# A change to a kernel

A Trainium2 kernel in raw Bass. Each change is traced through the code before it is run; then its result is given, and at the end why.

## The inputs

From the reference program:

~~~python
kernel_name = 'mk_prb_d1_jaxref_r8_9a9192'
~~~

The reference program's inputs, by name, type and shape:

~~~text
L0_attn_x: float32 [8, 1024, 128]
L0_attn_Wq: float32 [16, 128]
L0_attn_bq: float32 [16]
L0_attn_Wk: float32 [16, 128]
L0_attn_bk: float32 [16]
L0_attn_Wv: float32 [128, 128]
L0_attn_bv: float32 [128]
L0_attn_gamma: float32 [1]
L0_ffn_norm_weight: float32 [128]
L0_ffn_router_weight: float32 [16, 128]
L0_ffn_router_bias: float32 [16]
L0_ffn_fc1_weight: float32 [12, 512, 128]
L0_ffn_fc1_bias: float32 [12, 512]
L0_ffn_fc2_weight: float32 [12, 128, 512]
L0_ffn_fc2_bias: float32 [12, 128]
L0_ffn_constant_vectors: float32 [2, 128]
~~~

## The kernel

This version passes the check below. Parts that the changes do not touch are left out, as marked.

~~~python
from contextlib import ExitStack
import concourse.bass as bass
from concourse import mybir
F32 = mybir.dt.float32
BF16 = mybir.dt.bfloat16
I32 = mybir.dt.int32
ALU = mybir.AluOpType
ACT = mybir.ActivationFunctionType
AX = mybir.AxisListType
P = 128
B, M, C = 8, 1024, 128
T = B * M
NT = T // P
TB = M // P
H, DV, DQ = 8, 16, 2
HG = 4
NHG = H // HG
GT = 4
LAGS = 6
GW = GT * P
HALF = 512
QP = H * DQ
KROW = 64
HP = 32
PROWS = KROW + 3 * QP
NPROD = 3 * 3 * DQ
NROW = NPROD + 1
TILE = 64
ONES = TILE - 2
DIRS = 16
E, E_MLP, FFN = 16, 12, 512
FC = FFN // P
CAP = T * 2 // E
SLOTS = E_MLP * CAP
ST = CAP // P
SKIP = float(1 << 20)
BELOW = 1e30
EPS = 1e-5
SLOPE = 0.2
BH = 3
SCATTERS = ((0, 1, 2), (3, 4, 5), (6, 7))
GATHERS = ((0, 1), (2, 3), (4, 5), (6,), (7,))
NQ = M // HALF
PAIRS = HG // 2
NPB = NHG * NQ
UP = TB * PAIRS
NUB = NPB * UP
RING = 3
AHEAD = 2
BUFS = 4
GB = 2
EVAC = 4
TURN = 6
DENOM = 12
FINISH = 13
C_ID, C_TRI, C_KDIR, C_PDIR, C_RDIR, C_BO = 0, 128, 256, 384, 512, 640
C_DESC, C_SCALE, NCONST = 672, 688, 689
def constants():
    import math
    import numpy as np
    c = np.zeros((P, NCONST), np.float32)
    c[:, C_ID:C_ID + P] = np.eye(P)
    c[:, C_TRI:C_TRI + P] = -np.tril(np.ones((P, P)))
    step = 2 * math.pi / DIRS
    for j in range(DIRS):
        u = np.array([math.cos(j * step), math.sin(j * step)])
        before = np.array([math.cos((j - 1) * step), math.sin((j - 1) * step)])
        after = np.array([math.cos((j + 1) * step), math.sin((j + 1) * step)])
        p = np.array([-before[1], before[0]])
        r = np.array([-after[1], after[0]])
        p, r = p / (p @ u), r / (r @ u)
        for h in range(H):
            for d in range(DQ):
                row, col = d * H + h, h * DIRS + j
                c[KROW + row, C_KDIR + col] = u[d]
                c[row, C_PDIR + col] = p[d]
                c[row, C_RDIR + col] = r[d]
            c[h * DIRS + j, C_BO + h] = 1.0
    c[:, C_DESC:C_DESC + E] = E - np.arange(E)
    c[:, C_SCALE] = 1.0
    c[KROW:, C_SCALE] = 1.0 / math.sqrt(DQ)
    return c
def build(nc, x, consts, w_qk, b_qk, w_vr, b_v, r_b, n_w, n_w_row, w1t, b1, w2t, b2, cvec, gamma, out):
    parts_dram = nc.dram_tensor("parts_dram", [2, NROW * H, T], BF16, kind="Internal").ap()
    disp = nc.dram_tensor("disp", [SLOTS, C], F32, kind="Internal").ap()
    eout = nc.dram_tensor("eout", [SLOTS, C], F32, kind="Internal").ap()
    with ExitStack() as ctx:
        def sb(name, shape, dt=F32):
            return ctx.enter_context(nc.sbuf_tensor(name, shape, dt))
        def sem(name):
            return ctx.enter_context(nc.semaphore(name))
        y = sb("y", [P, NT, C])
        xn2 = sb("xn2", [P, NT, C])
        va = sb("va", [P, NT, H, DV + 1])
        cst = sb("cst", [P, NCONST])
# ... lines 96 to 111 left out
        y_scale, y_bias = s6, s4
        xs = sb("xs", [P, 2, GT, C])
        parts = sb("parts", [P, 2, 3, GW], BF16)
        hat1 = sb("hat1", [P, GW], BF16)
# ... lines 116 to 126 left out
        ot = sb("ot", [P, 2, HALF])
        rg = sb("rg", [P, GT, HG])
        att = sb("att", [P, 2, GT, HG, DV])
        rowones = sb("rowones", [1, M], BF16)
        ef = pr[:].rearrange("p k g m -> p (k g m)").rearrange("p (a m) -> p a m", m=M)
# ... lines 132 to 134 left out
        idx = sb("idx", [P, 2, NT], I32)
        idxs = sb("idxs", [P, 2, TB], I32)
        co = sb("co", [P, 5, NT])
        pflat = parts[:].rearrange("p u k m -> p (u k m)").bitcast(F32)
        rt = [ef[:, k, :] for k in range(2 * HG)]
# ... lines 140 to 143 left out
        small = rt[7].rearrange("p (k t) -> p k t", t=NT)
        top, total, inv, total2 = (small[:, k, :] for k in range(4))
        second = total2
        gate, rank, at, keep, tmp = (small[:, k:k + 2, :] for k in (4, 6, 8, 10, 12))
        rank_b = small[:, 14, :].bitcast(BF16).rearrange("p (k t) -> p k t", k=2)
        hs, dt_, yo = ef[:, 0:4, :], ef[:, 4, :], ef[:, 7, :]
        dd = [xs[:].rearrange("p u t c -> p (u t c)"), ef[:, 5, :]]
        b2s = pflat[:, 0:2 * C].rearrange("p (u c) -> p u c", c=C)
        g1 = xs[:].rearrange("p u (t k) c -> p u t k c", k=2)
        ps = ctx.enter_context(nc.psum_tensor("ps", [P, 8, HALF], F32))
        ps_t, ps_qk, ps_v, ps_p = ps[:, 0, :], ps[:, 1, :], ps[:, 2:4, :], ps[:, 6:8, :]
# ... lines 155 to 158 left out
        names = ("x_in0 x_in1 x_in2 x_in3 x_in4 x_in5 x_in6 x_in7 w_in zero_in const_rdy bns stat_d stat_a stat_rdy "
                 "xn_rdy tr_rdy xnt_rdy qk_rdy proj_rdy "
                 "v_rdy y_upd hi_rdy rem_rdy mid_rdy lo_rdy xn2_rdy v_evac lg_rdy parts_out0 parts_out1 dir_rdy ext_rdy "
                 "kmax_rdy bok_rdy hat1_rdy hat_rdy u_rdy ub_rdy shift_rdy shift_out0 shift_out1 "
                 "qz_init weighted gate_rdy row_step route max_rdy off_rdy reset_rdy r_exp cnt_rdy pos_rdy ztile init_rdy kz_init "
                 "ld0 ld1 vp_rdy s1 relu s2 exps pv acc_evac o_rdy rg_rdy att_rdy y_att "
                 "scat staged pool_step carry "
                 "ed0 ed1 etr edt fc1 gel fc2 yo_rdy yo_out gath0 gath1 comb final").split()
        S = {n: sem(n) for n in names}
        block = ctx.enter_context(nc.Block())
        DV1 = DV + 1
        NLOAD = 16 * 3 * HG
        GS = 2 * NT
        def wait_done(engine, name, count):
            if not (isinstance(count, int) and count <= 0):
                engine.wait_ge(S[name], count)
        def groups(engine, step, meanwhile={}):
            def locate(b, u):
                def at(lag):
                    before, v = (lag - u + 1) // 2, (u - lag) % 2
                    if isinstance(b, int) and not 0 <= 2 * b + u - lag < 2 * B:
                        return None
                    return b - before, v, 2 * (b - before) + v
                return at
            for n in range(LAGS):
                step(locate(n // 2, n % 2))
# ... lines 185 to 191 left out
        ONE = 1
        FROM_ONE = ("gel", "yo_rdy", "yo_out")
        CO0 = 2
        def unit_of(i):
            p, n = divmod(i, UP)
            return p, p // NQ % NHG, p % NQ, n // PAIRS, n % PAIRS
        def pass_at(b, hg, qh):
            return (b * NHG + hg) * NQ + qh
        @block.sync
        def _(sp):
            for b in range(B):
                sp.dma_start(y[:, bass.ts(b, TB), :],
                             x[bass.ts(b, M), :].rearrange("(t p) c -> p t c", p=P)).then_inc(S[f"x_in{b}"], 16)
            sp.wait_ge(S["init_rdy"], 1)
            sp.wait_ge(S["ztile"], 1)
# ... lines 207 to 211 left out
            for e in range(E_MLP):
                sp.dma_start(disp[e * CAP:(e + 1) * CAP, :].rearrange("(p j) c -> p (j c)", p=P),
                             ef[:, 3, :]).then_inc(S["zero_in"], 16)
            def store_parts(at):
                if at(0):
                    b, u, n = at(0)
                    cols = bass.ds(b * M + u * GW, GW)
                    sp.wait_ge(S["lo_rdy"], n + 1)
                    sp.dma_start(parts_dram[0, 0:NPROD * H, cols].rearrange("(i p) t -> p i t", i=3),
# ... lines 221 to 225 left out
                if at(5):
                    b, u, n = at(5)
                    if u == 1:
                        sp.wait_ge(S["shift_rdy"], b + 1)
                        for v in range(2):
                            sp.dma_start(parts_dram[0, NPROD * H:NROW * H, bass.ds(b * M + v * GW, GW)],
                                         shift[HP * v:HP * v + H, :]).then_inc(S[f"shift_out{v}"], 16)
            groups(sp, store_parts)
# ... lines 234 to 237 left out
            def load_operands(b, hg):
                if b > 0:
                    sp.wait_ge(S["s2"], UP * (pass_at(b - 1, hg, NQ - 1) + 1))
                for g in range(HG):
                    h = hg * HG + g
                    tok = bass.ts(b, M)
                    krows = parts_dram[1, :, tok].rearrange("(r h) t -> h r t", h=H)[h]
                    qrows = parts_dram[0, :, tok].rearrange("(r h) t -> h r t", h=H)[h]
                    r = TILE * (g // PAIRS) + NPROD * (g % PAIRS)
                    o = TILE * (g // PAIRS) + ONES + g % PAIRS
                    sp.dma_start(kz[r:r + NPROD, hg, g % PAIRS, :], krows[0:NPROD, :]).then_inc(S[f"ld{hg}"], 16)
                    sp.dma_start(q2[r:r + NPROD, hg, :], qrows[0:NPROD, :]).then_inc(S[f"ld{hg}"], 16)
                    sp.dma_start(q2[o:o + 1, hg, :], qrows[NPROD:NROW, :]).then_inc(S[f"ld{hg}"], 16)
            def store_sequence(s):
                sp.wait_ge(S["comb"], CO0 + TB // GB * (s + 1))
                sp.sem_inc(S["carry"], 1)
                sp.wait_ge(S["y_att"], NPB * (s + 1))
                sp.dma_start(out[bass.ts(s, M), :].rearrange("(t p) c -> p t c", p=P),
                             y[:, bass.ts(s, TB), :]).then_inc(S["final"], 16)
            for b in range(BH):
                for hg in range(NHG):
                    load_operands(b, hg)
            load_operands(BH, 0)
            sp.wait_ge(S["scat"], 16 * GS)
            def load_expert(e, u):
                for dst, src in ((w1[:, (2 * u) * FFN:(2 * u + 1) * FFN], w1t[bass.ds(e, 1), :, :].rearrange("a p f -> p (a f)")),
                                 (w1[:, (2 * u + 1) * FFN:(2 * u + 2) * FFN], w2t[bass.ds(e, 1), :, :].rearrange("a p f -> p (a f)")),
                                 (b1s[:, u, :], b1[bass.ds(e, 1), :, :].rearrange("a p f -> p (a f)")),
                                 (b2s[:, u, :], b2[bass.ds(e, 1), :].partition_broadcast(P)),
                                 (dd[u], disp[bass.ds(e * CAP, CAP), :].rearrange("(p j) c -> p (j c)", p=P))):
                    sp.dma_start(dst, src).then_inc(S[f"ed{u}"], 16)
            def store_expert(e):
                sp.wait_ge(S["yo_rdy"], ONE + e + 1)
                sp.dma_start(eout[bass.ds(e * CAP, CAP), :].rearrange("(p j) c -> p (j c)", p=P),
                             yo).then_inc(S["yo_out"], 16)
            load_expert(0, 0)
            sp.wait_ge(S["pv"], BH * NPB * TB)
            load_expert(1, 1)
            with sp.Fori(0, E_MLP // 2 - 1) as k:
                for u in range(2):
                    store_expert(2 * k + u)
                    load_expert(2 * k + u + 2, u)
            for u in range(2):
                store_expert(E_MLP - 2 + u)
            load_operands(BH, 1)
            for k in range(1, B - BH):
                for hg in range(NHG):
                    load_operands(k + BH, hg)
                for s in GATHERS[k - 1]:
                    store_sequence(s)
            for s in GATHERS[B - BH - 1]:
                store_sequence(s)
            sp.wait_ge(S["final"], 16 * B)
        @block.gpsimd
        def _(pool):
            pool.memset(onesb[:], 1.0)
            pool.memset(ef[:, 3, :], 0.0).then_inc(S["ztile"], 1)
            pool.memset(rowones[:], -1.0)
            pool.memset(va[:, :, :, DV:DV1], 1.0)
            pool.memset(vp[:], 0.0).then_inc(S["init_rdy"], 1)
            pool.memset(kz[:].rearrange("p a e m -> p (a e m)").bitcast(F32), 0.0)
            pool.memset(q2[:].rearrange("p a m -> p (a m)").bitcast(F32), 0.0).then_inc(S["qz_init"], 1)
            def prologue(at):
                if at(1):
                    b, u, n = at(1)
                    pool.wait_ge(S["hi_rdy"], n + 1)
                    wait_done(pool, "lo_rdy", n - 1)
                    pool.tensor_tensor(rem[0:PROWS, u, :], v32[0:PROWS, u, :], parts[0:PROWS, u, 0, :],
                                       ALU.subtract).then_inc(S["rem_rdy"], 1)
                if at(1):
                    b, u, n = at(1)
                    pool.wait_ge(S["mid_rdy"], n + 1)
                    pool.tensor_tensor(parts[0:PROWS, u, 2, :], rem[0:PROWS, u, :], parts[0:PROWS, u, 1, :],
                                       ALU.subtract).then_inc(S["lo_rdy"], 1)
            groups(pool, prologue)
            pool.wait_ge(S["zero_in"], 16 * E_MLP)
            restarts = reset.rearrange("p (e t) -> p e t", t=NT)
            pool.memset(restarts[:, :, 1:NT], 1.0)
            pool.memset(restarts[:, :, 0:1], 0.0).then_inc(S["reset_rdy"], 1)
            pool.wait_ge(S["v_evac"], 2 * B)
            pool.wait_ge(S["y_upd"], 2 * B)
            pool.wait_ge(S["xn2_rdy"], 2 * B)
            pool.wait_ge(S["zero_in"], 16 * E_MLP)
            def value_rows(b, hg):
                if b > 0:
                    pool.wait_ge(S["pv"], TB * (pass_at(b - 1, hg, NQ - 1) + 1))
                pool.tensor_copy(vp[:, hg, :, :, 0:DV1],
                                 va[:, bass.ts(b, TB), hg * HG:(hg + 1) * HG, :]).then_inc(S["vp_rdy"], 1)
            def add_attention(p):
                b, hg, qh = p // NPB, p // NQ % NHG, p % NQ
                pool.wait_ge(S["att_rdy"], p + 1)
                ys = y[:, bass.ds(b * TB + qh * GT, GT), hg * HG * DV:(hg + 1) * HG * DV]
                pool.tensor_tensor(ys, ys, att[:, p % 2, :, :, :].rearrange("p t g d -> p t (g d)"),
                                   ALU.add).then_inc(S["y_att"], 1)
            def stage(s, count):
                pool.tensor_copy(idxs[:], idx[:, :, bass.ds(s * TB, TB)]).then_inc(S["staged"], 1)
                pool.wait_ge(S["staged"], count)
                pool.sem_inc(S["carry"], 1)
            def scatter(s):
                pool.tensor_copy(xs[:].rearrange("p u t c -> p (u t) c"), xn2[:, bass.ds(s * TB, TB), :])
                stage(s, s + 1)
                for t in range(TB):
                    for k in range(2):
                        pool.indirect_dma_start(
                            out=disp, out_offset=bass.IndirectOffsetOnAxis(ap=idxs[:, k, t:t + 1], axis=0),
                            in_=xs[:, t // GT, t % GT, :], in_offset=None,
                            bounds_check=SLOTS - 1, oob_is_err=False).then_inc(S["scat"], 16)
                pool.wait_ge(S["scat"], 16 * 2 * TB * (s + 1))
            def gather(s):
                stage(s, B + s + 1)
                def fetch(i):
                    pool.wait_ge(S["comb"], TB // GB * s + i + 1)
                    pool.sem_inc(S["carry"], 1)
                    for t in range(GB):
                        for c in range(2):
                            pool.indirect_dma_start(
                                out=g1[:, i % 2, t, c, :], out_offset=None, in_=eout,
                                in_offset=bass.IndirectOffsetOnAxis(ap=idxs[:, c, GB * i + t:GB * i + t + 1], axis=0),
                                bounds_check=SLOTS - 1, oob_is_err=False).then_inc(S[f"gath{i % 2}"], 16)
                def combine(i):
                    g = g1[:, i % 2, :, :, :]
                    tiles = bass.ds(s * TB + GB * i, GB)
                    yt = y[:, tiles, :]
                    pool.wait_ge(S[f"gath{i % 2}"], 32 * GB * (TB // GB // 2 * s + i // 2 + 1))
                    pool.sem_inc(S["carry"], 1)
                    for c in range(2):
                        last = pool.tensor_tensor(g[:, :, c, :], g[:, :, c, :],
                                                  co[:, c, tiles].unsqueeze(2).broadcast_to([P, GB, C]), ALU.mult)
                    last.then_inc(S["weighted"], 1)
                    for c in range(2):
                        pool.wait_ge(S["weighted"], 2 * (TB // GB * s + i) + 1 + c)
                        pool.sem_inc(S["carry"], 1)
                        pool.tensor_tensor(yt, yt, g[:, :, c, :], ALU.add).then_inc(S["comb" if c else "weighted"], 1)
                for i in range(TB // GB):
                    fetch(i)
                    if i > 0:
                        combine(i - 1)
                combine(TB // GB - 1)
            def sequence(b, move, which, last):
                value_rows(b, 1)
                move(which[0])
                add_attention(pass_at(b, 0, 0))
                for s in which[1:]:
                    move(s)
                if not last:
                    value_rows(b + 1, 0)
                if move is gather:
                    pool.wait_ge(S["comb"], CO0 + TB // GB * (which[-1] + 1))
                for q in range(1, NPB):
                    add_attention(pass_at(b, 0, 0) + q)
            value_rows(0, 0)
            count = 0
            def link(ins):
                nonlocal count
                count += 1
                ins.then_inc(S["row_step"], 1)
                pool.wait_ge(S["row_step"], count)
            pool.wait_ge(S["gate_rdy"], 1)
            link(pool.tensor_scalar(tmp, rank, float(E_MLP), None, ALU.is_le))
            link(pool.tensor_tensor(keep, keep, tmp, ALU.mult))
            link(pool.tensor_tensor(co[:, 0:2, :], gate, keep, ALU.mult))
            link(pool.tensor_scalar(tmp, rank, -float(CAP), None, ALU.mult))
            link(pool.tensor_tensor(at, at, tmp, ALU.add))
            link(pool.tensor_scalar(tmp, keep, -SKIP, SKIP + SLOTS, ALU.mult, ALU.add))
            link(pool.tensor_tensor(at, at, tmp, ALU.add))
            link(pool.tensor_copy(idx[:], at))
            for n in range(3):
                link(pool.tensor_scalar(tmp, rank, float(E - 1 - n), None, ALU.is_equal))
                link(pool.tensor_tensor(tmp, tmp, gate, ALU.mult))
                link(pool.tensor_tensor(co[:, 2 + n, :], tmp[:, 0, :], tmp[:, 1, :], ALU.add))
            pool.sem_inc(S["route"], 1)
            for b in range(BH):
                sequence(b, scatter, SCATTERS[b], b == BH - 1)
            value_rows(BH, 0)
            with pool.Fori(0, B) as b:
                tiles = bass.ds(b * TB, TB)
                pool.wait_ge(S["scat"], 16 * GS)
                xb, yb = xn2[:, tiles, :], y[:, tiles, :]
                for k in range(3):
                    weight = co[:, 2 + k, tiles].unsqueeze(2).broadcast_to([P, TB, C])
                    what = xb if k == 0 else cv[:, k - 1, :].unsqueeze(1).broadcast_to([P, TB, C])
                    pool.tensor_tensor(xb, what, weight, ALU.mult).then_inc(S["pool_step"], 1)
                    pool.wait_ge(S["pool_step"], 7 * b + 2 * k + 1)
                    pool.sem_inc(S["carry"], 1)
                    pool.tensor_tensor(yb, yb, xb, ALU.add).then_inc(S["pool_step"], 1)
                    pool.wait_ge(S["pool_step"], 7 * b + 2 * k + 2)
                    pool.sem_inc(S["carry"], 1)
                pool.tensor_tensor(yb, yb, bvg[:].unsqueeze(1).broadcast_to([P, TB, C]), ALU.add
                                   ).then_inc(S["pool_step"], 1)
            pool.wait_ge(S["yo_out"], ONE + 16 * E_MLP)
            for k in range(B - BH):
                sequence(k + BH, gather, GATHERS[k], k == B - BH - 1)
        @block.scalar
        def _(act):
            for dst, src in ((cst[:], consts), (wqk[:], w_qk), (bqk[0:PROWS, :], b_qk), (wvr[:], w_vr),
                             (bvg[:], b_v.partition_broadcast(P)), (rb[:], r_b.partition_broadcast(P)), (nw[:], n_w),
                             (nwr[:], n_w_row.partition_broadcast(P)), (gam[:], gamma.partition_broadcast(P)),
                             (cv[:], cvec.partition_broadcast(P))):
                act.dma_start(dst, src).then_inc(S["w_in"], 16)
            act.wait_ge(S["stat_d"], 1)
            act.activation(rstd, s4, ACT.Sqrt).then_inc(S["stat_a"], 1)
            act.wait_ge(S["stat_d"], 2)
            act.activation(r2, s5, ACT.Sqrt).then_inc(S["stat_a"], 1)
            act.wait_ge(S["init_rdy"], 1)
            act.wait_ge(S["const_rdy"], 4)
            def prologue(at):
                if at(3):
                    b, u, n = at(3)
                    act.wait_ge(S["dir_rdy"], n + 1)
                    wait_done(act, "hat_rdy", n)
                    act.activation(hat1[:], ps_p[:, 0, :], ACT.Relu).then_inc(S["hat1_rdy"], 1)
                if at(6):
                    b, u, n = at(6)
                    if u == 1:
                        act.wait_ge(S["u_rdy"], n + 1)
                        wait_done(act, "shift_rdy", b)
                        act.copy(ub[:], ps_u).then_inc(S["ub_rdy"], 1)
                if at(1):
                    b, u, n = at(1)
                    act.wait_ge(S["qk_rdy"], n + 1)
                    wait_done(act, "rem_rdy", n - 1)
                    act.activation(v32[0:PROWS, u, :], ps_qk[0:PROWS, :], ACT.Identity, bias=bqk[0:PROWS, 0:1],
                                   scale=cst[0:PROWS, C_SCALE:C_SCALE + 1]).then_inc(S["v_rdy"], 1)
                    act.wait_ge(S["v_rdy"], n + 1)
                    wait_done(act, f"parts_out{u}", 64 * b)
                    wait_done(act, "dir_rdy", n - 1)
                    act.copy(parts[0:PROWS, u, 0, :], v32[0:PROWS, u, :]).then_inc(S["hi_rdy"], 1)
                    act.wait_ge(S["proj_rdy"], n + 1)
                    for half in range(2):
                        last = act.mul(va[:, bass.ds(b * TB + u * GT + 2 * half, 2), :, 0:DV],
                                       ps_v[:, half, :].rearrange("p (t c) -> p t c", t=2)[:, :, 0:C]
                                       .rearrange("p t (h d) -> p t h d", h=H), gam[:, 0:1])
                    last.then_inc(S["v_evac"], 1)
                if at(0):
                    b, u, n = at(0)
                    act.wait_ge(S["tr_rdy"], n + 1)
                    wait_done(act, "proj_rdy", n - 1)
                    act.copy(xnt[:, u, :], ps_t).then_inc(S["xnt_rdy"], 1)
                    for t in range(GT):
                        tt = bass.ds(b * TB + u * GT + t, 1)
                        yt = y[:, tt, :].rearrange("p a c -> p (a c)")
                        last = act.activation(yt, yt, ACT.Identity, scale=y_scale[:, tt], bias=y_bias[:, tt])
                    last.then_inc(S["y_upd"], 1)
                if at(1):
# ... lines 482 to 484 left out
            def expert_exponentials():
                act.wait_ge(S["off_rdy"], 1)
                act.activation(gate[:, 1, :], inv, ACT.Exp).then_inc(S["r_exp"], 1)
# ... lines 488 to 490 left out
            def evacuate(p):
                act.wait_ge(S["pv"], TB * (p + 1))
                wait_done(act, "o_rdy", p - 1)
                act.copy(ot[:, p % 2, :], acc[p % 2]).then_inc(S["acc_evac"], 1)
            def exponentials(i):
                p, hg, qh, kc, pair = unit_of(i)
                c = i // PAIRS
                act.wait_ge(S["s2"], i + 1)
                if pair == 0:
                    wait_done(act, "pv", c - BUFS + 1)
                act.activation(pr[:, c % BUFS, 2 * pair:2 * pair + 2, :], ring[i % RING], ACT.Exp, scale=SLOPE
                               ).then_inc(S["exps"], 1)
            def attention(b0, b1):
                first, end = b0 * NUB, b1 * NUB
                for i in range(first, end):
                    if i % UP == EVAC and i > first + UP:
                        evacuate(i // UP - 1)
                    if i == (BUFS - 1) * PAIRS:
                        act.wait_ge(S["route"], 1)
                    if i == BH * NUB:
                        act.wait_ge(S["yo_out"], ONE + 16 * E_MLP)
                    exponentials(i)
                evacuate(end // UP - 1)
            attention(0, BH)
            def take_turned(e):
                for half in range(2):
                    act.wait_ge(S["etr"], 2 * e + half + 1)
                    act.copy(dt_[:, half * HALF:(half + 1) * HALF], ps[:, half, :]).then_inc(S["edt"], 1)
            def expert(e, u, last):
                for n in range(2 * FC):
                    half, f = n // FC, n % FC
                    act.wait_ge(S["fc1"], 2 * FC * e + n + 1)
                    act.activation(hs[:, f, half * HALF:(half + 1) * HALF], ps[:, 2 + n % 4, :], ACT.Gelu,
                                   bias=b1s[:, u, f:f + 1]).then_inc(S["gel"], 1)
                if not last:
                    take_turned(e + 1)
            take_turned(0)
            with act.Fori(0, E_MLP // 2 - 1) as k:
                for u in range(2):
                    expert(2 * k + u, u, False)
            for u in range(2):
                expert(E_MLP - 2 + u, u, u == 1)
            attention(BH, B)
        @block.tensor
        def _(pe):
            pe.wait_ge(S["const_rdy"], 4)
            pe.wait_ge(S["init_rdy"], 1)
            def prologue(at):
# ... lines 539 to 545 left out
                if at(1):
# ... lines 547 to 551 left out
                    wait_done(pe, "lg_rdy", n)
                    for t in range(GT):
                        last = pe.matmul(ps_v[:, t // 2, (t % 2) * 256:(t % 2) * 256 + C + E],
                                         xnt[:, u, t * P:(t + 1) * P], wvr[:], start=True, stop=True)
                    last.then_inc(S["proj_rdy"], 1)
                if at(0):
                    b, u, n = at(0)
                    pe.wait_ge(S["xn_rdy"], n + 1)
                    wait_done(pe, "xnt_rdy", n)
                    for t in range(GT):
                        last = pe.transpose(ps_t[:, t * P:(t + 1) * P], xs[:, u, t, :], ident)
                    last.then_inc(S["tr_rdy"], 1)
                if at(2):
# ... lines 565 to 578 left out
            def scores(i):
                p, hg, qh, kc, pair = unit_of(i)
                if i % (NQ * UP) == 0:
                    pe.wait_ge(S[f"ld{hg}"], NLOAD * (p // NPB + 1))
                wait_done(pe, "exps", i - RING + 1)
                for k in range(2):
                    r = TILE * k
                    last = pe.matmul(ring[i % RING][:, k, :], kz[r:r + ONES, hg, pair, kc * P:(kc + 1) * P],
                                     q2[r:r + ONES, hg, qh * HALF:(qh + 1) * HALF], start=True, stop=True,
                                     tile_position=(r, 0))
                last.then_inc(S["s1"], 1)
            def shifted(i):
                p, hg, qh, kc, pair = unit_of(i)
                pe.wait_ge(S["relu"], i + 1)
                for k in range(2):
                    r = TILE * k
                    last = pe.matmul(ring[i % RING][:, k, :], kz[r:r + TILE, hg, pair, kc * P:(kc + 1) * P],
                                     q2[r:r + TILE, hg, qh * HALF:(qh + 1) * HALF], start=False, stop=True,
                                     tile_position=(r, 0), skip_group_check=True)
                last.then_inc(S["s2"], 1)
            def values(c, half):
                p, kc = divmod(c, TB)
                hg = p // NQ % NHG
                cols = slice(half * HALF // 2, (half + 1) * HALF // 2)
                pe.wait_ge(S["exps"], PAIRS * (c + 1))
                if kc == 0 and half == 0:
                    if p == 0:
                        pe.wait_ge(S["gate_rdy"], 1)
                    if p == BH * NPB:
                        pe.wait_ge(S["yo_rdy"], ONE + E_MLP)
                    pe.wait_ge(S["vp_rdy"], p // NQ + 1)
                    wait_done(pe, "att_rdy", p - 1)
                for g in range(HG):
                    last = pe.matmul(acc[p % 2][32 * g:32 * g + 32, cols], vp[:, hg, kc, g, :],
                                     pr[:, c % BUFS, g % PAIRS * 2 + g // PAIRS, cols],
                                     start=(kc == 0 and half == 0), stop=(kc == TB - 1), tile_position=(0, 32 * g),
                                     skip_group_check=True)
                if half:
                    last.then_inc(S["pv"], 1)
            def turn(p, t):
                if t == 0:
                    pe.wait_ge(S["acc_evac"], p + 1)
                last = pe.transpose(acc[p % 2][:, t * P:(t + 1) * P], ot[:, p % 2, t * P:(t + 1) * P], ident)
                if t == GT - 1:
                    last.then_inc(S["o_rdy"], 1)
            def attention(b0, b1):
                first, end = b0 * NUB, b1 * NUB
                for i in range(first, first + AHEAD):
                    scores(i)
                for i in range(first, end):
                    shifted(i)
                    if i + AHEAD < end:
                        scores(i + AHEAD)
                    if 0 <= i % UP - TURN < GT and i > first + UP:
                        turn(i // UP - 1, i % UP - TURN)
                    if i > first + PAIRS:
                        values((i - 3) // PAIRS, (i - 3) % PAIRS)
                for j in range(end - 3, end):
                    values(j // PAIRS, j % PAIRS)
                for t in range(GT):
                    turn(end // UP - 1, t)
            attention(0, BH)
            def turn_rows(e, u):
                pe.wait_ge(S[f"ed{u}"], 40 * (e - u) + 80)
                wait_done(pe, "edt", 2 * e)
                for half in range(2):
                    for t in range(4):
                        j = half * 4 + t
                        last = pe.transpose(ps[:, half, t * P:(t + 1) * P], dd[u][:, j * P:(j + 1) * P], ident)
                    last.then_inc(S["etr"], 1)
            def expert(e, u, last):
                pe.wait_ge(S["edt"], 2 * (e + 1))
                for n in range(2 * FC):
                    half, f = n // FC, n % FC
                    pe.wait_ge(S["gel"], ONE + 2 * FC * e + max(n - 3, 0))
                    if n == 2:
                        pe.wait_ge(S["att_rdy"], NPB * BH)
                    pe.matmul(ps[:, 2 + n % 4, :], w1[:, 2 * u * FFN + f * P:2 * u * FFN + (f + 1) * P],
                              dt_[:, half * HALF:(half + 1) * HALF], start=True, stop=True).then_inc(S["fc1"], 1)
# ... lines 658 to 678 left out
        def _(dve):
            step = [0]
            stat = S["bns"]
            def link(ins):
                step[0] += 1
                ins.then_inc(stat, 1)
                dve.wait_ge(stat, step[0])
            for name in FROM_ONE:
                dve.sem_inc(S[name], ONE)
            dve.sem_inc(S["comb"], CO0)
# ... lines 689 to 697 left out
            dve.tensor_scalar(bqk[0:PROWS, :], bqk[0:PROWS, :], cst[0:PROWS, C_SCALE:C_SCALE + 1], None, ALU.mult
                              ).then_inc(S["const_rdy"], 1)
            dve.tensor_scalar(bvg[:], bvg[:], gam[:, 0:1], None, ALU.mult).then_inc(S["const_rdy"], 1)
            me, se, mo, so = (bst[:, :, k] for k in (1, 2, 4, 5))
            link(dve.tensor_tensor(mean, me, mo, ALU.add))
# ... lines 703 to 707 left out
            link(dve.scalar_tensor_tensor(out=var, in0=s6, scalar=0.25, in1=var, op0=ALU.mult, op1=ALU.add))
            dve.tensor_scalar(s4, var, EPS, None, ALU.add).then_inc(S["stat_d"], 1)
            dve.wait_ge(S["stat_a"], 1)
            link(dve.reciprocal(rstd, rstd))
            dve.tensor_scalar(y_scale, rstd, 1.0, None, ALU.add).then_inc(S["stat_rdy"], 1)
            dve.scalar_tensor_tensor(out=y_bias, in0=mean, scalar=-1.0, in1=rstd, op0=ALU.mult, op1=ALU.mult
                                     ).then_inc(S["stat_rdy"], 1)
            link(dve.tensor_tensor(s7, var, rstd, ALU.mult))
            link(dve.tensor_tensor(s7, s7, rstd, ALU.mult))
            dve.tensor_scalar(s5, s7, EPS, None, ALU.add).then_inc(S["stat_d"], 1)
            dve.wait_ge(S["stat_a"], 2)
            dve.reciprocal(r2, r2).then_inc(S["stat_rdy"], 1)
            dve.wait_ge(S["stat_rdy"], 3)
            def prologue(at):
# ... lines 722 to 730 left out
                if at(6):
                    b, u, n = at(6)
                    if u == 1:
# ... lines 734 to 736 left out
                        dve.scalar_tensor_tensor(out=shift[:], in0=ps_u, scalar=1.0 / SLOPE, in1=ub[:],
                                                 op0=ALU.mult, op1=ALU.max).then_inc(S["shift_rdy"], 1)
                if at(3):
                    b, u, n = at(3)
                    dve.wait_ge(S["dir_rdy"], n + 1)
                    wait_done(dve, "kmax_rdy", b)
                    dve.tensor_reduce(kmax2[:, u:u + 1], ps_ku, AX.X, ALU.max).then_inc(S["ext_rdy"], 1)
                    dve.wait_ge(S["hat1_rdy"], n + 1)
                    wait_done(dve, "u_rdy", n - 1)
                    dve.scalar_tensor_tensor(out=hat[:, u, :], in0=ps_p[:, 1, :], scalar=0.0, in1=hat1[:],
                                             op0=ALU.max, op1=ALU.min).then_inc(S["hat_rdy"], 1)
                    if u == 1:
                        dve.wait_ge(S["ext_rdy"], n + 1)
                        dve.tensor_tensor(kmax[:], kmax2[:, 0:1], kmax2[:, 1:2], ALU.max).then_inc(S["kmax_rdy"], 1)
                        dve.wait_ge(S["kmax_rdy"], b + 1)
                        wait_done(dve, "u_rdy", 2 * b)
                        dve.tensor_scalar(bok[:], cbf[:, C_BO:C_BO + HP], kmax[:, 0:1], None, ALU.mult
                                          ).then_inc(S["bok_rdy"], 1)
                if at(1):
# ... lines 756 to 759 left out
                    dve.tensor_tensor(lg[:, tiles, :].rearrange("p (a t) e -> p a t e", a=2),
                                      ps_v.rearrange("p a (t c) -> p a t c", t=2)[:, :, :, C:C + E],
                                      r2[:, tiles].rearrange("p (a t) -> p a t", a=2).unsqueeze(3)
                                      .broadcast_to([P, 2, 2, E]), ALU.mult).then_inc(S["lg_rdy"], 1)
                if at(0):
                    b, u, n = at(0)
# ... lines 766 to 772 left out
            def tiles_of(v):
                return v.rearrange("p (t e) -> p t e", e=E)
            def per_tile(v):
                return v.unsqueeze(2).broadcast_to([P, NT, E])
            onehot = oh1, oh2
            descb = cbf[:, C_DESC:C_DESC + E].unsqueeze(1).broadcast_to([P, NT, E])
            def first_of_equals(k, value, largest):
                link(dve.tensor_tensor(tiles_of(rank_of), value, per_tile(largest), ALU.is_equal))
                link(dve.tensor_tensor(tiles_of(rank_of), tiles_of(rank_of), descb, ALU.mult))
                link(dve.tensor_reduce(rank[:, k, :], tiles_of(rank_of), AX.X, ALU.max))
                link(dve.tensor_copy(rank_b[:, k, :], rank[:, k, :]))
                link(dve.tensor_tensor(tiles_of(onehot[k]), tiles_of(rank_of), per_tile(rank_b[:, k, :]), ALU.is_equal))
            def first_choice():
                dve.wait_ge(S["zero_in"], 16 * E_MLP)
                dve.wait_ge(S["lg_rdy"], 2 * B)
                link(dve.tensor_tensor(lg[:], lg[:], rb[:].unsqueeze(1).broadcast_to([P, NT, E]), ALU.add))
                dve.tensor_reduce(top, lg[:], AX.X, ALU.max).then_inc(S["max_rdy"], 1)
                dve.wait_ge(S["max_rdy"], 1)
                first_of_equals(0, lg[:], top)
            def second_value():
                link(dve.scalar_tensor_tensor(out=ex, in0=oh1, scalar=-BELOW, in1=lg[:].rearrange("p t e -> p (t e)"),
                                              op0=ALU.mult, op1=ALU.add))
                link(dve.tensor_reduce(second, tiles_of(ex), AX.X, ALU.max))
                dve.tensor_tensor(inv, second, top, ALU.subtract).then_inc(S["off_rdy"], 1)
            def second_choice():
                first_of_equals(1, tiles_of(ex), second)
            groups(dve, prologue, {0: first_choice, 2: second_value, 3: second_choice})
            dve.tensor_tensor(cnt.rearrange("p (e t) -> p e t", t=NT), oh1.rearrange("p (t e) -> p e t", e=E),
                              oh2.rearrange("p (t e) -> p e t", e=E), ALU.add).then_inc(S["cnt_rdy"], 1)
            dve.memset(gate[:, 0, :], 1.0)
            dve.wait_ge(S["cnt_rdy"], 1)
            dve.wait_ge(S["reset_rdy"], 1)
            dve.tensor_tensor_scan(incl, reset, cnt, 0.0, ALU.mult, ALU.add).then_inc(S["cnt_rdy"], 1)
            dve.wait_ge(S["pos_rdy"], 1)
            pos = ps_acc.rearrange("p a m -> p (a m)").rearrange("p (e t) -> p t e", t=NT)
            for k in range(2):
                dve.tensor_tensor(tiles_of(prod[k]), pos, tiles_of(onehot[k]), ALU.mult).then_inc(stat, 1)
                step[0] += 1
            dve.wait_ge(stat, step[0])
# ... lines 812 to 820 left out
            link(dve.reciprocal(inv, total2))
            dve.tensor_tensor(gate, gate, inv.unsqueeze(1).broadcast_to([P, 2, NT]), ALU.mult).then_inc(S["gate_rdy"], 1)
            def turned(p):
                return acc[p % 2].rearrange("p (t g c) -> p t g c", g=HG, c=32)
            def denominators(p):
                dve.wait_ge(S["o_rdy"], p + 1)
                dve.reciprocal(rg[:], turned(p)[:, :, :, DV]).then_inc(S["rg_rdy"], 1)
            def finish(p):
                dve.wait_ge(S["rg_rdy"], p + 1)
                wait_done(dve, "y_att", p - 1)
                dve.tensor_tensor(att[:, p % 2, :, :, :], turned(p)[:, :, :, 0:DV],
                                  rg[:].unsqueeze(3).broadcast_to([P, GT, HG, DV]), ALU.mult
                                  ).then_inc(S["att_rdy"], 1)
            def attention(b0, b1):
                first, end = b0 * NUB, b1 * NUB
                for i in range(first, end):
                    done = i // UP - 1 if i > first + UP else None
                    if done is not None and i % UP == DENOM:
                        denominators(done)
                    if done is not None and i % UP == FINISH:
                        finish(done)
                    dve.wait_ge(S["s1"], i + 1)
                    s = ring[i % RING]
                    dve.tensor_scalar(s, s, 0.0, 1.0 / SLOPE - 1.0, ALU.max, ALU.mult).then_inc(S["relu"], 1)
                denominators(end // UP - 1)
                finish(end // UP - 1)
# ... lines 847 to 857 left out
_INS = ("x", "consts", "w_qk", "b_qk", "w_vr", "b_v", "r_b", "n_w", "n_w_row", "w1t", "b1", "w2t", "b2", "cvec",
        "gamma")
def layouts(i):
# ... lines 861 to 863 left out
    rows = {}
    for n, width in (("W", C), ("b", 1)):
        r = np.zeros((PROWS, width), np.float32)
        r[0:3 * QP] = np.tile(q[n], (3, 1))
        r[KROW:] = np.tile(k[n], (3, 1))
        rows[n] = r
# ... lines 870 to 886 left out
def kernel(**inputs):
# ... lines 888 to 893 left out
    for name in _INS:
        v = np.ascontiguousarray(laid[name])
        arrays[f"in_{name}"] = v
        args.append(nc.dram_tensor(f"in_{name}", v.shape, mybir.dt.from_np(v.dtype), kind="ExternalInput").ap())
    out = nc.dram_tensor("out", [T, C], F32, kind="ExternalOutput").ap()
# ... lines 899 to 902 left out
~~~

## The check

Each version is built for the chip and then run in the instruction-level simulator with its race detector on. The run must end, and the outputs must be finite and agree with the reference within bounds. A version can fail by a data race, a semaphore race, a deadlock, NaN or inf, wrong values, a read of memory that it has not written, or a refusal by the build. The simulator fills memory that was never written with NaN and refuses most reads of bytes that still belong to an earlier tile.

## Change 1, to the kernel above

~~~diff
--- before.py
+++ after.py
@@ -37,9 +37,10 @@
 BELOW = 1e30
 EPS = 1e-5
 SLOPE = 0.2
-BH = 3
-SCATTERS = ((0, 1, 2), (3, 4, 5), (6, 7))
-GATHERS = ((0, 1), (2, 3), (4, 5), (6,), (7,))
+BH = 4
+STORES = ((0, 1), (2, 3), (4, 5), (6, 7))
+NG = T // P // 2
+TAKEN = 1
 NQ = M // HALF
 PAIRS = HG // 2
 NPB = NHG * NQ
@@ -283,9 +284,9 @@
             for k in range(1, B - BH):
                 for hg in range(NHG):
                     load_operands(k + BH, hg)
-                for s in GATHERS[k - 1]:
+                for s in STORES[k - 1]:
                     store_sequence(s)
-            for s in GATHERS[B - BH - 1]:
+            for s in STORES[B - BH - 1]:
                 store_sequence(s)
             sp.wait_ge(S["final"], 16 * B)
         @block.gpsimd
@@ -333,58 +334,81 @@
                 pool.tensor_copy(idxs[:], idx[:, :, bass.ds(s * TB, TB)]).then_inc(S["staged"], 1)
                 pool.wait_ge(S["staged"], count)
                 pool.sem_inc(S["carry"], 1)
-            def scatter(s):
-                pool.tensor_copy(xs[:].rearrange("p u t c -> p (u t) c"), xn2[:, bass.ds(s * TB, TB), :])
-                stage(s, s + 1)
-                for t in range(TB):
-                    for k in range(2):
+            def paced(p, j, count):
+                pool.wait_ge(S["exps"], UP * p + 1 + j * (UP - 3) // count)
+                pool.sem_inc(S["carry"], 1)
+            def share(p, first, last, total):
+                n = last - first - TAKEN
+                q = min(p - first, n)
+                return range(q * total // n, min(q + 1, n) * total // n)
+            def scatter(p):
+                mine = share(p, 0, BH * NPB, GS)
+                for j, m in enumerate(mine):
+                    s, t, k = m // (2 * TB), m // 2 % TB, m % 2
+                    if m % (2 * TB) == 0:
+                        wait_done(pool, "scat", 16 * m)
+                        pool.tensor_copy(xs[:].rearrange("p u t c -> p (u t) c"), xn2[:, bass.ds(s * TB, TB), :])
+                        stage(s, s + 1)
+                    paced(p, j, len(mine))
+                    pool.indirect_dma_start(
+                        out=disp, out_offset=bass.IndirectOffsetOnAxis(ap=idxs[:, k, t:t + 1], axis=0),
+                        in_=xs[:, t // GT, t % GT, :], in_offset=None,
+                        bounds_check=SLOTS - 1, oob_is_err=False).then_inc(S["scat"], 16)
+            def fetch(g, p, j, count):
+                s, i = divmod(g, TB // GB)
+                if i == 0:
+                    stage(s, B + s + 1)
+                pool.wait_ge(S["comb"], g + 1)
+                pool.sem_inc(S["carry"], 1)
+                for t in range(GB):
+                    for c in range(2):
+                        paced(p, 2 * GB * j + 2 * t + c, 2 * GB * count)
                         pool.indirect_dma_start(
-                            out=disp, out_offset=bass.IndirectOffsetOnAxis(ap=idxs[:, k, t:t + 1], axis=0),
-                            in_=xs[:, t // GT, t % GT, :], in_offset=None,
-                            bounds_check=SLOTS - 1, oob_is_err=False).then_inc(S["scat"], 16)
-                pool.wait_ge(S["scat"], 16 * 2 * TB * (s + 1))
-            def gather(s):
-                stage(s, B + s + 1)
-                def fetch(i):
-                    pool.wait_ge(S["comb"], TB // GB * s + i + 1)
+                            out=g1[:, g % 2, t, c, :], out_offset=None, in_=eout,
+                            in_offset=bass.IndirectOffsetOnAxis(ap=idxs[:, c, GB * i + t:GB * i + t + 1], axis=0),
+                            bounds_check=SLOTS - 1, oob_is_err=False).then_inc(S[f"gath{g % 2}"], 16)
+            def combine(g, added):
+                rows = g1[:, g % 2, :, :, :]
+                tiles = bass.ds(GB * g, GB)
+                yt = y[:, tiles, :]
+                pool.wait_ge(S[f"gath{g % 2}"], 32 * GB * (g // 2 + 1))
+                pool.sem_inc(S["carry"], 1)
+                for c in range(2):
+                    last = pool.tensor_tensor(rows[:, :, c, :], rows[:, :, c, :],
+                                              co[:, c, tiles].unsqueeze(2).broadcast_to([P, GB, C]), ALU.mult)
+                last.then_inc(S["weighted"], 1)
+                pool.wait_ge(S["y_att"], added)
+                for c in range(2):
+                    pool.wait_ge(S["weighted"], 2 * g + 1 + c)
                     pool.sem_inc(S["carry"], 1)
-                    for t in range(GB):
-                        for c in range(2):
-                            pool.indirect_dma_start(
-                                out=g1[:, i % 2, t, c, :], out_offset=None, in_=eout,
-                                in_offset=bass.IndirectOffsetOnAxis(ap=idxs[:, c, GB * i + t:GB * i + t + 1], axis=0),
-                                bounds_check=SLOTS - 1, oob_is_err=False).then_inc(S[f"gath{i % 2}"], 16)
-                def combine(i):
-                    g = g1[:, i % 2, :, :, :]
-                    tiles = bass.ds(s * TB + GB * i, GB)
-                    yt = y[:, tiles, :]
-                    pool.wait_ge(S[f"gath{i % 2}"], 32 * GB * (TB // GB // 2 * s + i // 2 + 1))
-                    pool.sem_inc(S["carry"], 1)
-                    for c in range(2):
-                        last = pool.tensor_tensor(g[:, :, c, :], g[:, :, c, :],
-                                                  co[:, c, tiles].unsqueeze(2).broadcast_to([P, GB, C]), ALU.mult)
-                    last.then_inc(S["weighted"], 1)
-                    for c in range(2):
-                        pool.wait_ge(S["weighted"], 2 * (TB // GB * s + i) + 1 + c)
-                        pool.sem_inc(S["carry"], 1)
-                        pool.tensor_tensor(yt, yt, g[:, :, c, :], ALU.add).then_inc(S["comb" if c else "weighted"], 1)
-                for i in range(TB // GB):
-                    fetch(i)
-                    if i > 0:
-                        combine(i - 1)
-                combine(TB // GB - 1)
-            def sequence(b, move, which, last):
-                value_rows(b, 1)
-                move(which[0])
-                add_attention(pass_at(b, 0, 0))
-                for s in which[1:]:
-                    move(s)
-                if not last:
-                    value_rows(b + 1, 0)
-                if move is gather:
-                    pool.wait_ge(S["comb"], CO0 + TB // GB * (which[-1] + 1))
-                for q in range(1, NPB):
-                    add_attention(pass_at(b, 0, 0) + q)
+                    pool.tensor_tensor(yt, yt, rows[:, :, c, :], ALU.add).then_inc(S["comb" if c else "weighted"], 1)
+            def gather(p):
+                mine = share(p, BH * NPB, B * NPB, NG)
+                for j, g in enumerate(mine):
+                    new = g % (TB // GB) == 0
+                    if g > 0 and new:
+                        combine(g - 1, max(p - 1, BH * NPB))
+                    fetch(g, p, j, len(mine))
+                    if g > 0 and not new:
+                        combine(g - 1, max(p - 1, BH * NPB))
+                    if g == NG - 1:
+                        combine(g, max(p - 1, BH * NPB))
+            def attention(b0, b1, move):
+                for p in range(b0 * NPB, b1 * NPB):
+                    b = p // NPB
+                    if p % NPB == 0:
+                        value_rows(b, 1)
+                    if p % NPB == NQ and b + 1 < B:
+                        value_rows(b + 1, 0)
+                    move(p)
+                    if p > b0 * NPB:
+                        settle(p - 1)
+                settle(b1 * NPB - 1)
+            def settle(p):
+                if p >= BH * NPB:
+                    done = share(p + 1, BH * NPB, B * NPB, NG)
+                    pool.wait_ge(S["comb"], CO0 + (NG if done.stop == NG else max(done.stop - 1, 0)))
+                add_attention(p)
             value_rows(0, 0)
             count = 0
             def link(ins):
@@ -406,9 +430,7 @@
                 link(pool.tensor_tensor(tmp, tmp, gate, ALU.mult))
                 link(pool.tensor_tensor(co[:, 2 + n, :], tmp[:, 0, :], tmp[:, 1, :], ALU.add))
             pool.sem_inc(S["route"], 1)
-            for b in range(BH):
-                sequence(b, scatter, SCATTERS[b], b == BH - 1)
-            value_rows(BH, 0)
+            attention(0, BH, scatter)
             with pool.Fori(0, B) as b:
                 tiles = bass.ds(b * TB, TB)
                 pool.wait_ge(S["scat"], 16 * GS)
@@ -425,8 +447,7 @@
                 pool.tensor_tensor(yb, yb, bvg[:].unsqueeze(1).broadcast_to([P, TB, C]), ALU.add
                                    ).then_inc(S["pool_step"], 1)
             pool.wait_ge(S["yo_out"], ONE + 16 * E_MLP)
-            for k in range(B - BH):
-                sequence(k + BH, gather, GATHERS[k], k == B - BH - 1)
+            attention(BH, B, gather)
         @block.scalar
         def _(act):
             for dst, src in ((cst[:], consts), (wqk[:], w_qk), (bqk[0:PROWS, :], b_qk), (wvr[:], w_vr),
~~~

### Trace

1. The hunks in order.
 - Constants: `BH` 3 to 4; `SCATTERS` and `GATHERS` replaced by `STORES`, `NG` = 32, `TAKEN` = 1. `BH` also moves the phase split on every engine.
 - sync: `store_sequence` iterates `STORES`.
 - gpsimd helpers: `paced` waits on `exps`; `share` splits moves over passes; `scatter`, `fetch`, `combine`, `gather`, `attention`, `settle` touch `xs`/`g1`, `idxs`, `y`, `disp`, `eout`, and `scat`, `gath0/1`, `staged`, `weighted`, `comb`, `y_att`, `carry`.
 - gpsimd body: both phases call `attention`; the separate `value_rows(BH, 0)` goes.

2. Constants: NT = 64, TB = 8, NPB = 4, UP = 16, NUB = 64, GS = 128. The first phase is passes 0..15 (units 0..255), the second is passes 16..31.

3. Does `share` cover each item once? For scatter n = 15: p = 0 gives 0..7, p = 7 gives 59..67, p = 14 gives 119..127, p = 15 gives `range(128, 128)`. For gather p = 16 gives 0,1; p = 23 gives 14,15,16; p = 30 gives 29,30,31; p = 31 is empty. Full coverage. `combine(31)` runs at p = 30.

4. Can `xs` or `idxs` be overwritten under a scatter? At m = 16, `wait_done(pool, "scat", 16 * m)` asks for 256, exactly the 16 DMAs issued so far times 16. The refill of both buffers comes after it. At m = 112 it asks for 1792, again every issued DMA. The Trainium skill's DMA page warns that DMAs sharing a semaphore make intermediate counts ambiguous; here the count is always the total issued, so it is exact. The final batch is covered by `pool.wait_ge(S["scat"], 16 * GS)` in the loop, and by sync's equal wait before `dd[0]` reuses `xs`.

5. Gather slots. `fetch(g)` waits `comb` >= g+1; with CO0 = 2 that means `combine(g-2)` finished, which frees `g1[:, g % 2]`. `combine(g)` waits `gath{g%2}` >= 64*(g//2+1); each fetch adds 4*16 = 64, and the next fetch on that semaphore follows this combine. For g = 4, `combine(3)` precedes `stage(1, 10)`, so no DMA still reads `idxs` when it changes. Staged counts run 1..8, then 9..16. Closed. `weighted`: c = 0 waits 2g+1, c = 1 waits 2g+2; two increments per g match.

6. Are the updates of `y` ordered? Before `move(p)`, additions through p-2 are issued, so `y_att` reaches p-1; `combine(g-1, max(p - 1, BH * NPB))` asks for exactly that. At p = 16 or 17 it asks for 16. In the other direction, `settle(16)` runs after move(17), share stop 4, combines 0..2 done: it asks 2+3 = 5, which is reached. `settle(29)` sees stop 32 and asks 34, after `combine(31)`. `settle(31)` also asks 34. Both directions carry a wait that can be met.

7. Could pacing deadlock? The largest wait in pass p is `exps` >= 16p+1+12, meaning unit 16p+12. The `finish(p-1)` on vector stands at unit 16p+13 and needs `y_att` >= p-2, while Pool has already supplied p-1. The `values` of pass p need `att_rdy` >= p-1, from `finish(p-2)`, which needs `y_att` >= p-3. `settle(p-1)` needs `finish(p-1)`, reached without further Pool work. No cycle. In pass 0, `route` is incremented before Pool's first pacing wait, so the scalar wait at unit 6 opens.

8. `value_rows`: at p = 14 it does (4,0), at p = 16 (4,1). `vp_rdy` order is (0,0),(0,1),(1,0)..., matching `p // NQ + 1`. At p = 4b the copy waits `pv` >= 32b, the end of pass 4b-1; those passes' rows were already supplied. The removed standalone (BH,0) call is replaced by p = 14. At p = 30, b+1 = 8 is skipped by `b + 1 < B`.

9. Sync: k = 1 loads b = 5, then stores 0,1. Store 1 needs `comb` >= 10, `combine(7)`, which runs at p = 20 before fetch 8. k = 2 loads b = 6, then stores 2,3, needing `combine(15)` at p = 23. Load b = 7 follows, before pass 28 needs it. Stores 4,5 need `combine(23)` at p = 27 and `y_att` >= 24; stores 6,7 need 34 and 32. All eight outputs are stored, each after both kinds of update of its rows. `final` reaches 128.

10. Does the split disturb buffer parity? `att`, `ot` and `acc` use p % 2, and 16 is even; `pr` uses c % 4, and 128 is a multiple. The ring is different: 192 % 3 = 0 but 256 % 3 = 1. At the exit, the last `values` waits `exps` >= 256, so the tensor engine has seen all ring reads before `turn_rows` reuses banks 0 and 1.

11. At re-entry, `scores(256)` uses `ring[1]` and `scores(257)` uses `ring[2]` before any `relu` wait; formerly `ring[2]` was first written by `scores(194)`, after `shifted(192)`. Could vector still read an expert result there? The ring's banks and the fc2 lines are left out. If `ring[2]` were the fc2 output banks, the waits in `scores`, `ld0` and `exps` >= 255, would not protect them. The printed placement `pe.wait_ge(S["yo_rdy"], ONE + E_MLP)` stands before the first `acc` write, which indicates that `acc` shares the fc2 output, leaving the ring on the transpose and fc1 banks. The `n == 2` wait on `att_rdy`, at bank 4, points weakly the other way. This stays a residual risk.

12. Does the last `yb` add of the Pool loop precede the first combine? The staging copy in `fetch(0)` is waited through `staged`, and `combine(0)` waits on `weighted`, incremented by a Pool instruction issued after that add. Each core works on its own 16 partitions for elementwise operations, per the Trainium skill's GPSIMD page, so these `y` bytes stay with one core.

13. Operands keep their forms: the same indirect DMAs, the same SBUF elementwise ops on Pool, no new memory.

14. Weighing: the redistributed moves, the counts and the waits all agree. The riskiest new access is the combine into `y` beside delayed attention additions, closed by `pool.wait_ge(S["y_att"], added)` and the `comb` wait in `settle`. The ring phase shift is a possible PSUM race that the printed lines do not establish. The forecast is a pass, with that reservation.

Verdict before the run: it passes the check (chance of passing: 69 in 100).

### Result

The version passed the check. It also gave the right result on a Trainium2 chip.

## Why change 1 passed

A near version failed with a data race:

~~~text
RaceCondition: Single-core race (core 0)
WRITE(idxs) without proper synchronization with prior op READ(idxs) that updates gath1 to 80, but this WRITE only waited on gath1 >= 64.
Prior Instruction I-1536 :  PL DMACopy out=[dt.float32@xs_set+512:[[1024, 128], [1, 128]]] in=[dt.float32@eout_set:[[128, 12288], [1, 128]], dt.int32@idxs_set+6:[[16, 128], [1, 1]], R[Pool_val_12287_1534]] queue=qPoolDynamic mode=Copy oob_is_err=False cce_op=AluOpType.bypass single_packet=False ant_dge_precooked=False  update:S[gath1]+=16
Current Instruction I-1568 :  PL TensorCopy out=[dt.int32@idxs_set:[[16, 128], [1, 16]]] in=[dt.int32@idx_set+8:[[128, 128], [64, 2], [1, 8]]]  update:S[staged]++1
~~~

From that version to this one:

~~~diff
--- before.py
+++ after.py
@@ -386,6 +386,9 @@
                 mine = share(p, BH * NPB, B * NPB, NG)
                 for j, g in enumerate(mine):
+                    new = g % (TB // GB) == 0
+                    if g > 0 and new:
+                        combine(g - 1, max(p - 1, BH * NPB))
                     fetch(g, p, j, len(mine))
-                    if g > 0:
+                    if g > 0 and not new:
                         combine(g - 1, max(p - 1, BH * NPB))
                     if g == NG - 1:
@@ -405,5 +408,5 @@
                 if p >= BH * NPB:
                     done = share(p + 1, BH * NPB, B * NPB, NG)
-                    pool.wait_ge(S["comb"], CO0 + max(done.stop - 1, 0))
+                    pool.wait_ge(S["comb"], CO0 + (NG if done.stop == NG else max(done.stop - 1, 0)))
                 add_attention(p)
             value_rows(0, 0)
~~~

The passing version could most easily have broken when `stage` overwrites the single buffer `idxs` while indirect DMAs still read their offsets from it. `if g > 0 and new: combine(g - 1, ...)` now stands before `fetch(g, p, j, len(mine))`. At g = 4, `combine(3)` waits for `gath1` >= 128, the full count of fetches 1 and 3. `combine(2)` has already waited for `gath0` >= 128. Only then does `stage(1, 10)` write.

The near version fetched first. Its message names the pair: a Pool DMA reading `idxs_set+6` (i = 3, first row of the pair) that brings `gath1` to 80, and the TensorCopy from `idx_set+8`, which is s = 1. The only `gath1` wait by then was 64, from `combine(1)`. Pool issue order does not cover a DMA's read. The deciding rule comes from the message, and the Trainium skill's DMA page agrees that the completion semaphore is the ordering available.

The kernel before the change was safe because `gather(s)` ended with `combine(TB // GB - 1)` before the next `stage`. In the scatters of the passing version, `wait_done(pool, "scat", 16 * m)` does the same job. The version also gave the right result on the chip; the near version on a chip is not run.

The trace in hindsight. The forecast was right. Step 5 decided it: `combine(3)` precedes `stage(1, 10)`, which is the order the near version lacked. One number is false. Step 7 gives the largest pacing wait as 16p + 13. A pass holds at most 9 scatter DMAs or 12 gather DMAs, so `j * (UP - 3) // count` is at most 11, and the largest wait is `exps` >= 16p + 12, which is unit 16p + 11. The slip is on the safe side, and the step's conclusion of no cycle stands. The recount gives `share` ranges 59..67 and 14..16 and `comb` targets 5, 10 and 34, as written. Step 11 rested on left-out ring and fc2 lines and guessed the bank layout. The two passes show no failure from the ring phase shift, but the printed lines still do not show which wait orders those banks.

To carry over. When per-sequence moves are flattened into one stream over passes, check at each sequence boundary that the last indirect DMAs reading a single-buffered index tile have been waited for before the tile is restaged.
